# Attention scores as four 32-column tiles per key block, with each chunk's queries staged by DMA into two alternating buffers

A Trainium2 kernel in raw Bass, reviewed for correctness before it was run.

## The reference

~~~python
import numpy as np
import jax
import jax.numpy as jnp
def _softmax(x, axis=-1):
    return jax.nn.softmax(x, axis=axis)
def _gelu(x):
    return jax.nn.gelu(x, approximate=True)
def _silu(x):
    return jax.nn.silu(x)
def _sigmoid(x):
    return jax.nn.sigmoid(x)
def _layernorm(x, axis=-1, eps=1e-5):
    m = jnp.mean(x, axis=axis, keepdims=True)
    v = jnp.var(x, axis=axis, keepdims=True)
    return (x - m) / jnp.sqrt(v + eps)
def _scatter_add(tgt, idx, src, axis=0):
    return tgt.at[idx].add(src)
def _segment_sum(src, seg, n):
    return jax.ops.segment_sum(src, seg, n)
kernel_name = 'mk_conv_attn_hybrid_d2_conv_nchw128_1d9f73'
def setup_inputs(seed: int = 0):
    np.random.seed(seed)
    _w = jnp.asarray
    def _rec_inputs():
        import jax
        import jax.numpy as jnp
        _gk = jax.random.key(seed)
        x = -0.0005207 + 1.001 * jax.random.normal(jax.random.fold_in(_gk, 1), (4, 128, 64, 64), jnp.float32)
        return x
    x = _rec_inputs()
    def _L0_conv_setup():
        import jax, jax.numpy as jnp
        import numpy as np
        B, C, H, W = (4, 128, 64, 64)
        D_STATE, D_CONV, EXPAND = (16, 4, 2)
        D_INNER = EXPAND * C
        DT_RANK = (C + 15) // 16
        PS = 4
        L = H * W
        def _gelu(x):
            return jax.nn.gelu(x, approximate=False)
        def _dwconv2d(x, w, b):
            y = jax.lax.conv_general_dilated(x, w, (1, 1), 'SAME', dimension_numbers=('NCHW', 'OIHW', 'NCHW'), feature_group_count=x.shape[1])
            return y + b[None, :, None, None]
        key = jax.random.key(seed)
        k = jax.random.split(key, 16)
        n = lambda i, s, sc=0.02: jax.random.normal(k[i], s, jnp.float32) * sc
        A_log = jnp.log(jnp.broadcast_to(jnp.arange(1, D_STATE + 1, dtype=jnp.float32), (D_INNER, D_STATE)))
        return {'x': jax.random.normal(k[0], (B, C, H, W), jnp.float32), 'pe': n(1, (L, C), 0.02), 'norm_g': jnp.ones(C), 'norm_b': jnp.zeros(C), 'conv1_w': n(2, (C, 1, 3, 3), 0.1), 'conv1_b': jnp.zeros(C), 'ca1_w': n(3, (C // 4, C), 0.1), 'ca2_w': n(4, (C, C // 4), 0.1), 'conv2_w': n(5, (C, 1, 3, 3), 0.1), 'conv2_b': jnp.zeros(C), 'head_w': n(6, (1, C), 0.1), 'head_b': jnp.zeros(1), 'in_proj_w': n(7, (2 * D_INNER, C)), 'conv1d_w': n(8, (D_INNER, D_CONV), 0.2), 'conv1d_b': jnp.zeros(D_INNER), 'x_proj_w': n(9, (DT_RANK + 2 * D_STATE, D_INNER)), 'dt_proj_w': n(10, (D_INNER, DT_RANK), 0.5), 'dt_proj_b': jnp.full((D_INNER,), -4.6), 'A_log': A_log, 'D': jnp.ones(D_INNER), 'out_proj_w': n(11, (C, D_INNER))}
    _L0_conv_all = _L0_conv_setup()
    _L0_conv_in = {k: v for k, v in _L0_conv_all.items() if k in ('pe', 'norm_g', 'norm_b', 'conv1_w', 'conv1_b', 'ca1_w', 'ca2_w', 'conv2_w', 'conv2_b', 'head_w', 'head_b', 'in_proj_w', 'conv1d_w', 'conv1d_b', 'x_proj_w', 'dt_proj_w', 'dt_proj_b', 'A_log', 'D', 'out_proj_w', )}
    del _L0_conv_all
    def _L1_attn_setup():
        import jax, jax.numpy as jnp
        import numpy as np
        HEADS = 4
        DIM_HEAD = 32
        SCALE = 10.0
        EPS = 1e-12
        def l2norm_axis1(t):
            denom = jnp.clip(jnp.linalg.norm(t, ord=2, axis=1, keepdims=True), EPS)
            return t / denom
        key = jax.random.key(seed)
        k1, k2, k3 = jax.random.split(key, 3)
        B, N, C = (4, 4096, 128)
        dim = HEADS * DIM_HEAD
        x = jax.random.normal(k1, (B, N, C), dtype=jnp.float32)
        W_qkv = jax.random.normal(k2, (C, 3 * dim), dtype=jnp.float32) * (1.0 / np.sqrt(C))
        W_out = jax.random.normal(k3, (dim, C), dtype=jnp.float32) * (1.0 / np.sqrt(dim))
        b_out = jnp.zeros((C,), dtype=jnp.float32)
        return {'x': x, 'W_qkv': W_qkv, 'W_out': W_out, 'b_out': b_out}
    _L1_attn_all = _L1_attn_setup()
    _L1_attn_in = {k: v for k, v in _L1_attn_all.items() if k in ('W_qkv', 'W_out', 'b_out', )}
    del _L1_attn_all
    def _L1_ffn_setup():
        import jax, jax.numpy as jnp
        import numpy as np
        B, N, D, C, E, K = (8, 8192, 128, 128, 8, 2)
        key = jax.random.key(seed)
        k0, k1, k2 = jax.random.split(key, 3)
        x = jax.random.normal(k0, (B, N, D), dtype=jnp.float32)
        router_w = jax.random.normal(k1, (D, E), dtype=jnp.float32) * 0.05
        router_b = jnp.zeros((E,), dtype=jnp.float32)
        expert_w = jax.random.normal(k2, (E, D, C), dtype=jnp.float32) * (1.0 / np.sqrt(D))
        expert_b = jnp.zeros((E, C), dtype=jnp.float32)
        return {'x': x, 'router_w': router_w, 'router_b': router_b, 'expert_w': expert_w, 'expert_b': expert_b}
    _L1_ffn_all = _L1_ffn_setup()
    _L1_ffn_in = {k: v for k, v in _L1_ffn_all.items() if k in ('router_w', 'router_b', 'expert_w', 'expert_b', )}
    del _L1_ffn_all
    return {
        "x": x,
        "L0_conv_pe": _L0_conv_in["pe"],
        "L0_conv_norm_g": _L0_conv_in["norm_g"],
        "L0_conv_norm_b": _L0_conv_in["norm_b"],
        "L0_conv_conv1_w": _L0_conv_in["conv1_w"],
        "L0_conv_conv1_b": _L0_conv_in["conv1_b"],
        "L0_conv_ca1_w": _L0_conv_in["ca1_w"],
        "L0_conv_ca2_w": _L0_conv_in["ca2_w"],
        "L0_conv_conv2_w": _L0_conv_in["conv2_w"],
        "L0_conv_conv2_b": _L0_conv_in["conv2_b"],
        "L0_conv_head_w": _L0_conv_in["head_w"],
        "L0_conv_head_b": _L0_conv_in["head_b"],
        "L0_conv_in_proj_w": _L0_conv_in["in_proj_w"],
        "L0_conv_conv1d_w": _L0_conv_in["conv1d_w"],
        "L0_conv_conv1d_b": _L0_conv_in["conv1d_b"],
        "L0_conv_x_proj_w": _L0_conv_in["x_proj_w"],
        "L0_conv_dt_proj_w": _L0_conv_in["dt_proj_w"],
        "L0_conv_dt_proj_b": _L0_conv_in["dt_proj_b"],
        "L0_conv_A_log": _L0_conv_in["A_log"],
        "L0_conv_D": _L0_conv_in["D"],
        "L0_conv_out_proj_w": _L0_conv_in["out_proj_w"],
        "L1_attn_W_qkv": _L1_attn_in["W_qkv"],
        "L1_attn_W_out": _L1_attn_in["W_out"],
        "L1_attn_b_out": _L1_attn_in["b_out"],
        "L1_ffn_router_w": _L1_ffn_in["router_w"],
        "L1_ffn_router_b": _L1_ffn_in["router_b"],
        "L1_ffn_expert_w": _L1_ffn_in["expert_w"],
        "L1_ffn_expert_b": _L1_ffn_in["expert_b"],
    }
def reference(x, L0_conv_pe, L0_conv_norm_g, L0_conv_norm_b, L0_conv_conv1_w, L0_conv_conv1_b, L0_conv_ca1_w, L0_conv_ca2_w, L0_conv_conv2_w, L0_conv_conv2_b, L0_conv_head_w, L0_conv_head_b, L0_conv_in_proj_w, L0_conv_conv1d_w, L0_conv_conv1d_b, L0_conv_x_proj_w, L0_conv_dt_proj_w, L0_conv_dt_proj_b, L0_conv_A_log, L0_conv_D, L0_conv_out_proj_w, L1_attn_W_qkv, L1_attn_W_out, L1_attn_b_out, L1_ffn_router_w, L1_ffn_router_b, L1_ffn_expert_w, L1_ffn_expert_b):
    import jax
    import jax.numpy as jnp
    def _L0_conv_ref(x, pe, norm_g, norm_b, conv1_w, conv1_b, ca1_w, ca2_w, conv2_w, conv2_b, head_w, head_b, in_proj_w, conv1d_w, conv1d_b, x_proj_w, dt_proj_w, dt_proj_b, A_log, D, out_proj_w):
        import jax, jax.numpy as jnp
        import numpy as np
        B, C, H, W = (4, 128, 64, 64)
        D_STATE, D_CONV, EXPAND = (16, 4, 2)
        D_INNER = EXPAND * C
        DT_RANK = (C + 15) // 16
        PS = 4
        L = H * W
        def _gelu(x):
            return jax.nn.gelu(x, approximate=False)
        def _dwconv2d(x, w, b):
            y = jax.lax.conv_general_dilated(x, w, (1, 1), 'SAME', dimension_numbers=('NCHW', 'OIHW', 'NCHW'), feature_group_count=x.shape[1])
            return y + b[None, :, None, None]
        x_adapted = x
        feat = _gelu(_dwconv2d(x_adapted, conv1_w, conv1_b))
        ca = feat.mean((2, 3))
        ca = jax.nn.sigmoid(jnp.maximum(ca @ ca1_w.T, 0.0) @ ca2_w.T)
        feat = feat * ca[:, :, None, None]
        feat = _gelu(_dwconv2d(feat, conv2_w, conv2_b))
        scores = jax.nn.sigmoid(jnp.einsum('bchw,oc->bohw', feat, head_w)[:, 0] + head_b[0])
        pv = jnp.var(x_adapted, axis=1, ddof=1)
        final_scores = 0.7 * scores + 0.3 * jax.nn.sigmoid(pv * 10.0)
        Hp, Wp = (H // PS, W // PS)
        sm = final_scores.reshape(B, Hp, PS, Wp, PS).mean((2, 4)).reshape(B, Hp * Wp)
        idx = jnp.argsort(-sm, axis=1)
        p_y, p_x = (idx // Wp, idx % Wp)
        offs_y = jnp.repeat(jnp.arange(PS), PS)
        offs_x = jnp.tile(jnp.arange(PS), PS)
        pix_y = p_y[:, :, None] * PS + offs_y[None, None, :]
        pix_x = p_x[:, :, None] * PS + offs_x[None, None, :]
        order = (pix_y * W + pix_x).reshape(B, L)
        pe_re = pe[order]
        x_re = jnp.take_along_axis(x_adapted.reshape(B, C, L), jnp.broadcast_to(order[:, None, :], (B, C, L)), axis=2)
        x1 = x_re.transpose(0, 2, 1) + pe_re
        mu = x1.mean(-1, keepdims=True)
        var = ((x1 - mu) ** 2).mean(-1, keepdims=True)
        x1n = (x1 - mu) * jax.lax.rsqrt(var + 1e-05) * norm_g + norm_b
        xz = x1n @ in_proj_w.T
        xm, z = (xz[..., :D_INNER], xz[..., D_INNER:])
        xp = jnp.pad(xm.transpose(0, 2, 1), ((0, 0), (0, 0), (D_CONV - 1, 0)))
        xc = jax.lax.conv_general_dilated(xp, conv1d_w[:, None, :], (1,), 'VALID', dimension_numbers=('NCH', 'OIH', 'NCH'), feature_group_count=D_INNER)
        xc = jax.nn.silu(xc + conv1d_b[None, :, None]).transpose(0, 2, 1)
        dbc = xc @ x_proj_w.T
        dt_low = dbc[..., :DT_RANK]
        Bc = dbc[..., DT_RANK:DT_RANK + D_STATE]
        Cc = dbc[..., DT_RANK + D_STATE:]
        dt = jax.nn.softplus(dt_low @ dt_proj_w.T + dt_proj_b)
        A = -jnp.exp(A_log)
        dA = jnp.exp(dt[..., None] * A)
        dBx = dt[..., None] * Bc[:, :, None, :] * xc[..., None]
        def step(h, inp):
            dA_t, dBx_t, C_t = inp
            h = dA_t * h + dBx_t
            return (h, jnp.einsum('bds,bs->bd', h, C_t))
        h0 = jnp.zeros((B, D_INNER, D_STATE), xc.dtype)
        _, ys = jax.lax.scan(step, h0, (dA.transpose(1, 0, 2, 3), dBx.transpose(1, 0, 2, 3), Cc.transpose(1, 0, 2)))
        y = ys.transpose(1, 0, 2) + D * xc
        y = y * jax.nn.silu(z)
        out_m = y @ out_proj_w.T
        inv = jnp.argsort(order, axis=1)
        out_flat = jnp.take_along_axis(out_m.transpose(0, 2, 1), jnp.broadcast_to(inv[:, None, :], (B, C, L)), axis=2)
        return out_flat.reshape(B, C, H, W)
    def _L1_attn_ref(x, W_qkv, W_out, b_out):
        import jax, jax.numpy as jnp
        import numpy as np
        HEADS = 4
        DIM_HEAD = 32
        SCALE = 10.0
        EPS = 1e-12
        def l2norm_axis1(t):
            denom = jnp.clip(jnp.linalg.norm(t, ord=2, axis=1, keepdims=True), EPS)
            return t / denom
        B, N, C = x.shape
        qkv = jnp.einsum('bnc,ce->bne', x, W_qkv)
        q, k, v = jnp.split(qkv, 3, axis=-1)
        q = q.reshape(B, N, HEADS, DIM_HEAD)
        k = k.reshape(B, N, HEADS, DIM_HEAD)
        v = v.reshape(B, N, HEADS, DIM_HEAD)
        q = l2norm_axis1(q)
        k = l2norm_axis1(k)
        sim = jnp.einsum('bihd,bjhd->bhij', q, k) * SCALE
        attn = jax.nn.softmax(sim, axis=-1)
        out = jnp.einsum('bhij,bjhd->bhid', attn, v)
        out = out.transpose(0, 2, 1, 3).reshape(B, N, HEADS * DIM_HEAD)
        return jnp.einsum('bne,ec->bnc', out, W_out) + b_out
    def _L1_ffn_ref(x, router_w, router_b, expert_w, expert_b):
        import jax, jax.numpy as jnp
        import numpy as np
        B, N, D, C, E, K = (8, 8192, 128, 128, 8, 2)
        router_probs = jax.nn.softmax(x @ router_w + router_b, axis=-1)
        top_p, top_i = jax.lax.top_k(router_probs, K)
        top_p = top_p / jnp.sum(top_p, axis=-1, keepdims=True)
        expert_out = jnp.einsum('bnd,edc->bnec', x, expert_w) + expert_b
        gathered = jnp.take_along_axis(expert_out, top_i[..., None], axis=2)
        return jnp.einsum('bnk,bnkc->bnc', top_p, gathered)
    def _gn(v, G=32, eps=1e-5):
        B_, C_, H_, W_ = v.shape
        g = v.reshape(B_, G, C_ // G, H_, W_)
        m = jnp.mean(g, axis=(2, 3, 4), keepdims=True)
        s = jnp.var(g, axis=(2, 3, 4), keepdims=True)
        return ((g - m) / jnp.sqrt(s + eps)).reshape(v.shape)
    def _ln_c(v, eps=1e-6):
        m = jnp.mean(v, axis=1, keepdims=True)
        s = jnp.var(v, axis=1, keepdims=True)
        return (v - m) / jnp.sqrt(s + eps)
    def _ln_t(v, eps=1e-5):
        m = jnp.mean(v, axis=-1, keepdims=True)
        s = jnp.var(v, axis=-1, keepdims=True)
        return (v - m) / jnp.sqrt(s + eps)
    def _to_tokens(v):
        B_, C_, H_, W_ = v.shape
        return v.reshape(B_, C_, H_ * W_).transpose(0, 2, 1)
    def _from_tokens(t, like):
        B_, C_, H_, W_ = like.shape
        return t.transpose(0, 2, 1).reshape(B_, C_, H_, W_)
    x = x + _L0_conv_ref(_gn(x), L0_conv_pe, L0_conv_norm_g, L0_conv_norm_b, L0_conv_conv1_w, L0_conv_conv1_b, L0_conv_ca1_w, L0_conv_ca2_w, L0_conv_conv2_w, L0_conv_conv2_b, L0_conv_head_w, L0_conv_head_b, L0_conv_in_proj_w, L0_conv_conv1d_w, L0_conv_conv1d_b, L0_conv_x_proj_w, L0_conv_dt_proj_w, L0_conv_dt_proj_b, L0_conv_A_log, L0_conv_D, L0_conv_out_proj_w)
    t = _to_tokens(x)
    t = t + _L1_attn_ref(_ln_t(t), L1_attn_W_qkv, L1_attn_W_out, L1_attn_b_out)
    t = t + _L1_ffn_ref(_ln_t(t), L1_ffn_router_w, L1_ffn_router_b, L1_ffn_expert_w, L1_ffn_expert_b)
    x = _from_tokens(t, x)
    return x
_drawn_inputs = setup_inputs
def setup_inputs(seed=0):
    import zlib
    import numpy as np
    out = dict(_drawn_inputs(seed))
    spreads = {'L0_conv_norm_g': (1.0, 0.6),
     'L0_conv_norm_b': (0.0, 0.767),
     'L0_conv_conv1_b': (0.0, 0.8),
     'L0_conv_conv2_b': (0.0, 0.705),
     'L0_conv_conv1d_b': (0.0, 0.344),
     'L0_conv_dt_proj_b': (-4.599999904632568, 0.6),
     'L0_conv_D': (1.0, 0.6),
     'L1_attn_b_out': (0.0, 2.0),
     'L1_ffn_router_b': (0.0, 0.8),
     'L1_ffn_expert_b': (0.0, 2.0)}
    factors = {'L0_conv_pe': 8.0,
     'L0_conv_conv1_w': 7.561,
     'L0_conv_ca1_w': 8.0,
     'L0_conv_ca2_w': 8.0,
     'L0_conv_conv2_w': 8.0,
     'L0_conv_head_w': 6.744,
     'L0_conv_in_proj_w': 2.687,
     'L0_conv_conv1d_w': 2.942,
     'L0_conv_x_proj_w': 8.0,
     'L0_conv_dt_proj_w': 8.0,
     'L0_conv_A_log': 8.0,
     'L1_attn_W_qkv': 8.0,
     'L1_attn_W_out': 8.0,
     'L1_ffn_router_w': 3.178,
     'L1_ffn_expert_w': 2.786}
    for name, (base, spread) in spreads.items():
        noise = np.random.default_rng([zlib.crc32(name.encode()), seed]).standard_normal(out[name].shape)
        drawn = base * np.exp(spread * noise) if base else spread * noise
        out[name] = jnp.asarray(drawn.astype(out[name].dtype))
    for name, factor in factors.items():
        out[name] = (out[name] * factor).astype(out[name].dtype)
    return out
~~~

## The kernel before

This version passed the check below.

Parts that the change does not touch are left out, as marked.

~~~python
import numpy as np
import concourse.bass as bass
from concourse import mybir
from contextlib import ExitStack
F32, BF16, F16, I32 = mybir.dt.float32, mybir.dt.bfloat16, mybir.dt.float16, mybir.dt.int32
ALU, ACT, AX = mybir.AluOpType, mybir.ActivationFunctionType, mybir.AxisListType
B, C, H, W = 4, 128, 64, 64
L = H * W
PS = 4
NP_ = (H // PS) * (W // PS)
TT = NP_ // 128
OFF = PS * PS
NT = TT * OFF
DI, DS, DR, DC = 2 * C, 16, C // 16, 4
HD = DI // 128
CH = 512
NCH = L // CH
PW = W + 2
HEADS, DH = 4, 32
SCALE = 10.0
NE = 8
SPLIT = 4096.0
SAFE = 60.0
ARENA = 44032
# ... lines 25 to 31 left out
class Kernel:
    def __init__(self, nc, ctx, ins, out, batches=B):
# ... lines 34 to 36 left out
        def sb(name, shape, dt=F32):
            return ctx.enter_context(nc.sbuf_tensor(name, shape, dt))
# ... lines 39 to 73 left out
        self.ps = ctx.enter_context(nc.psum_tensor("ps", [128, 8 * CH], F32))
    def sem(self, name):
        if name not in self.sems:
            self.sems[name] = self.ctx.enter_context(self.nc.semaphore(name))
# ... lines 78 to 196 left out
def score_and_sort(k, b):
# ... lines 198 to 202 left out
    NG, PT, RG = 4, 4, H // 4
    S = k.small
# ... lines 205 to 229 left out
    def pair(i, g):
        return (NG * i + g) % 3
    def group(t, g):
        return t[:, g * RG * W:(g + 1) * RG * W].rearrange("p (h w) -> p h w", w=W)
    with nc.Block() as block:
# ... lines 235 to 339 left out
        def _(act):
# ... lines 341 to 352 left out
            for g in range(NG):
                act.wait_ge(taps_s, (NG + g + 1) * (9 - PT))
                act.activation(group(feat, g), group(feat, g), ACT.Gelu, scale=ca, bias=k.cols[:, C_B2:C_B2 + 1]).then_inc(gelu[1], 1)
            act.wait_ge(head, 1)
            act.wait_ge(stored, 32)
# ... lines 358 to 367 left out
        def _(pe):
            pe.wait_ge(gn_in, 1)
            pe.matmul(k.bank(0, 2), k.group[:, :, :].rearrange("p a b -> p (a b)"), g2, start=True, stop=True).then_inc(gn_sum, 1)
            pe.wait_ge(diag_s, 2 * PT)
            pe.wait_ge(xn, 1)
# ... lines 373 to 436 left out
XC_AT, SZ_AT, DBC_AT, XI_AT = 0, 8192, 16384, 20480
STEPS_AT = 33792
def halves(t):
    return t.rearrange("p (h n) -> p h n", h=HD)
class Steps:
    def __init__(self, k, dt_bank):
        self.k, self.dt_bank = k, dt_bank
        at = [STEPS_AT]
        def take(cols):
            at[0] += cols
            return k.at(at[0] - cols, cols)
        self.dt, self.u = [take(HD * CH) for _ in range(2)], [take(HD * CH) for _ in range(2)]
        self.ab, self.onep, self.rx = take(HD * CH), take(HD * CH), take(HD * CH)
# ... lines 450 to 462 left out
    def tensor_dt(self, pe, c):
        k = self.k
        for h in range(HD):
            last = pe.matmul(k.bank(self.dt_bank + h), k.dtw[:, h * 128:(h + 1) * 128], self.dbc[:, cols_of(c)], start=True, stop=True)
        last.then_inc(self.dt_mm, 1)
    def scalar_abs_exp(self, act, c):
# ... lines 469 to 483 left out
    def scalar_high(self, act, c, q):
        act.activation(self.pieces[q][0:96, :], self.dbc[0:96, cols_of(c)], ACT.Copy).then_inc(self.hi_s, 1)
    def scalar_middle(self, act, c, q):
        act.wait_ge(self.r_s, c + 1)
# ... lines 488 to 494 left out
    def pool_remainder(self, pool, c, q):
        self.pool_wait(pool, self.hi_s, c + 1)
        pool.tensor_tensor(self.rest[0:64, :], self.dbc[0:64, cols_of(c)], self.pieces[q][0:64, :], ALU.subtract).then_inc(self.r_s, 1)
    def pool_low(self, pool, c, q):
        self.pool_wait(pool, self.mid_s, c + 1)
        pool.tensor_tensor(self.pieces[q][0:32, :], self.rest[0:32, :], self.pieces[q][0:32, :], ALU.subtract).then_inc(self.pc_s, 1)
    def pool_softplus(self, pool, c, q, part):
# ... lines 502 to 508 left out
        if part == 2:
            self.pool_wait(pool, self.dt_s, c * 2 + 1)
            pool.tensor_tensor(halves(self.u[q]), halves(self.dt[q]), self.xc[:, :, cols_of(c)], ALU.mult).then_inc(self.dt_s, 1)
def project(k):
    steps = Steps(k, 5)
# ... lines 514 to 519 left out
    xi_mm, z_mm, xp_mm, xi_ev, z_ev, xp_ev, tap_s, xc_s = (k.sem(n) for n in (
        "xi_mm", "z_mm", "xproj_mm", "xi_ready", "z_ready", "dbc_ready", "taps_added", "xc_ready"))
    with nc.Block() as block:
        @block.tensor
        def _(pe):
            def xproj(c):
                pe.wait_ge(xc_s, c * HD + HD)
                pe.wait_ge(xp_ev, c + 1)
                for h in range(HD):
                    last = pe.matmul(k.bank(4), k.xpw[:, h, :], xc[:, h, cols_of(c)], start=h == 0, stop=h == HD - 1)
                last.then_inc(xp_mm, 1)
            def inproj(c):
                for h in range(HD):
                    pe.wait_ge(xi_ev, c * HD + (h + 1))
                    pe.matmul(k.bank(h), k.wx[:, h * 128:(h + 1) * 128], x1[:, cols_of(c)], start=True, stop=True).then_inc(xi_mm, 1)
                for h in range(HD):
                    pe.wait_ge(z_ev, c * HD + (h + 1))
                    pe.matmul(k.bank(2 + h), k.wz[:, h * 128:(h + 1) * 128], x1[:, cols_of(c)], start=True, stop=True).then_inc(z_mm, 1)
            inproj(0)
            for c in range(1, 4):
                inproj(c)
                xproj(c - 1)
                if c == 2:
                    pe.wait_ge(xp_ev, 2)
                    steps.tensor_dt(pe, 0)
            with pe.Fori(4, NCH) as c:
                inproj(c)
                xproj(c - 1)
            xproj(NCH - 1)
        @block.scalar
        def _(act):
            def keep_xi(c):
                for h in range(HD):
                    act.wait_ge(xi_mm, c * HD + (h + 1))
                    act.activation(xi[:, h, cols_of(c, CH, DC - 1)], k.bank(h), ACT.Copy).then_inc(xi_ev, 1)
            def silu_x(c):
                for h in range(HD):
                    act.wait_ge(tap_s, c * (HD * DC) + (HD * (DC - 1) + h + 1))
                    act.activation(xc[:, h, cols_of(c)], xc[:, h, cols_of(c)], ACT.Silu,
                                   bias=k.cols[:, C_CB + h:C_CB + h + 1]).then_inc(xc_s, 1)
            def silu_z(c):
                for h in range(HD):
                    act.wait_ge(z_mm, c * HD + (h + 1))
                    act.activation(sz[:, h, cols_of(c)], k.bank(2 + h), ACT.Silu).then_inc(z_ev, 1)
            def keep_dbc(c):
                act.wait_ge(xp_mm, c + 1)
                act.activation(dbc[:, cols_of(c)], k.bank(4), ACT.Copy).then_inc(xp_ev, 1)
            for s, n in ((xi_ev, HD), (z_ev, HD), (xp_ev, 1)):
                act.sem_inc(s, n)
            def body(c):
                keep_xi(c)
                silu_x(c - 1)
# ... lines 572 to 574 left out
            silu_z(0)
            body(1)
            act.wait_ge(xp_ev, 2)
            steps.scalar_high(act, 0, 0)
            body(2)
            steps.scalar_middle(act, 0, 0)
            body(3)
            k.ready_table(act, ACT.Exp, 1)
            steps.scalar_abs_exp(act, 0)
            steps.scalar_one_plus(act, 0)
            k.ready_table(act, ACT.Silu, 2)
            with act.Fori(4, NCH - 2) as c:
                body(c)
            steps.scalar_log(act, 0)
            body(NCH - 2)
            body(NCH - 1)
            silu_x(NCH - 1)
            keep_dbc(NCH - 1)
        @block.vector
        def _(dve):
            def convolve(c):
                dve.wait_ge(xi_ev, c * HD + (2 * HD))
                for t in range(DC):
                    for h in range(HD):
                        src, w, out = xi[:, h, cols_of(c, CH, t)], k.taps[:, h, t:t + 1], xc[:, h, cols_of(c)]
                        if t == 0:
                            dve.tensor_scalar(out, src, w, None, ALU.mult).then_inc(tap_s, 1)
# ... lines 602 to 605 left out
            dve.wait_ge(k.sem("xi_pad"), 1)
            with dve.Fori(0, 5) as c:
                convolve(c)
            steps.vector_rounding(dve, 0)
            with dve.Fori(5, NCH) as c:
                convolve(c)
        @block.gpsimd
# ... lines 613 to 621 left out
    k.clear()
def cols_of(c, n=CH, at=0):
    return slice(c * n + at, (c + 1) * n + at) if isinstance(c, int) else bass.ds(c * n + at, n)
def scan(k):
    nc = k.nc
# ... lines 627 to 637 left out
    def pooled(s):
        return s % 4 != 3
    NP = sum(pooled(s) for s in range(DS))
    NV = DS - NP
    def count(kind, c, s):
        n = NP if kind else NV
        if s < 0:
            return c * n + sum(pooled(i) == kind for i in range(s + DS + 1))
        return c * n + (n + sum(pooled(i) == kind for i in range(s + 1)))
    def chunks(body, eng):
        for q in range(2):
            body(q, q, True)
        with eng.Fori(1, NCH // 2 - 1) as cc:
            for q in range(2):
                body(cc * 2 + q, q, True)
        body(NCH - 2, 0, True)
        body(NCH - 1, 1, False)
    def first(c):
        return isinstance(c, int) and c == 0
    with nc.Block() as block:
        @block.tensor
        def _(pe):
            def total(c, s):
                pe.wait_ge(hp_s if pooled(s) else hv_s, count(pooled(s), c, s))
                if s == 0:
                    pe.wait_ge(fin_s, c + 1)
                    for h in range(HD):
                        pe.matmul(k.bank(6 + h), k.dmat[:, h, :], xc[:, h, cols_of(c)], start=True, stop=False)
                for h in range(HD):
                    last = pe.matmul(k.bank(6 + h), k.ident[:, :], halves(g[s % 4])[:, h, :], start=False, stop=s == DS - 1)
                last.then_inc(y_mm, 1)
            def body(c, q, more):
                pe.wait_ge(pc_s, c + 1)
                for s in range(DS):
# ... lines 672 to 677 left out
                    if s >= 4:
                        total(c, s - 4)
                    elif not first(c):
                        total(c - 1, s - 4 + DS)
                    if more and s == 0:
                        pe.wait_ge(rx_s, c * 2 + 2)
                        steps.tensor_dt(pe, c + 1)
            chunks(body, pe)
            for s in range(DS - 4, DS):
                total(NCH - 1, s)
        @block.scalar
        def _(act):
            def body(c, q, more):
                act.wait_ge(dt_s, c * 2 + 1)
                for s in range(DS):
# ... lines 693 to 708 left out
                    if more and s == 10:
                        steps.scalar_log(act, c + 1)
            chunks(body, act)
        @block.gpsimd
        def _(pool):
            def wait(sem, value):
                steps.pool_wait(pool, sem, value)
            def body(c, q, more):
                for s in range(DS):
                    wait(sc_s, c * (2 * DS) + (2 * s + 2 + 8))
# ... lines 719 to 733 left out
            pool.sem_inc(hp_s, NP)
            chunks(body, pool)
        @block.vector
        def _(dve):
# ... lines 738 to 743 left out
            def finish(c):
                dve.wait_ge(y_mm, c * DS + (DS + 4))
                dve.tensor_tensor(sz[:, :, cols_of(c)], k.bank(6, 2 * CH).rearrange("p (h n) -> p h n", h=HD), sz[:, :, cols_of(c)],
                                  ALU.mult).then_inc(fin_s, 1)
            def body(c, q, more):
                inject(c, q, 0)
                for s in range(DS):
# ... lines 751 to 768 left out
                    if more and s == 8:
                        steps.vector_rounding(dve, c + 1)
                    if s == 2 and not first(c):
                        finish(c - 1)
            dve.sem_inc(dbx_s, 2)
# ... lines 774 to 778 left out
            steps.credit_first(dve)
            chunks(body, dve)
            finish(NCH - 1)
    k.clear()
T_AT = 20480
def unsort(k, b):
# ... lines 785 to 788 left out
    t_ev = k.sem("tokens_ready")
    with nc.Block() as block:
        @block.sync
        def _(sp):
# ... lines 793 to 801 left out
        def _(pe):
            for i in range(NT):
                u, o = i // OFF, i % OFF
                for h in range(HD):
                    first = u * 128 * OFF + o
                    last = pe.matmul(k.ps[:, i * 128:(i + 1) * 128], y[:, h, first:first + 127 * OFF + 1:OFF], k.outw[:, h, :],
                                     start=h == 0, stop=h == HD - 1)
                if i % 4 == 3:
                    last.then_inc(o_mm, 1)
            pe.wait_ge(o_ev, NT // 4)
            for g in range(NT // 4):
                t, o4 = g // 4, g % 4
                for u in range(TT):
                    pe.matmul(k.bank(g), k.permt[:, u, t * 128:(t + 1) * 128], om[:, u * OFF * 128 + o4 * CH:u * OFF * 128 + (o4 + 1) * CH],
                              start=u == 0, stop=False)
                pe.wait_ge(xp_s, g + 1)
                for j in range(4):
                    last = pe.matmul(k.bank(g, 128, 128 * j), xp[:, g * CH + 128 * j:g * CH + 128 * j + 128], k.ident[:, :],
                                     start=False, stop=j == 3)
                last.then_inc(t_mm, 1)
        @block.scalar
# ... lines 823 to 839 left out
def normalize(k, dve, act, tn_at, x_at, eps):
    x, tn = k.at(x_at, L), k.at(tn_at, L)
    S = k.small
# ... lines 843 to 846 left out
    if act is not None:
        act.wait_ge(var_s, 1)
        act.activation(rs, rs, ACT.Sqrt).then_inc(std_s, 1)
        return
    for i in range(NT):
        dve.bn_aggr(mv[:, i, :], st[:, i, :]).then_inc(st_s, 1)
# ... lines 853 to 860 left out
TN_AT, TNT_AT = 24576, 28672
QF_AT, KF_AT, KH_AT, KL_AT, QH_AT, QL_AT = 0, 4096, 8192, 10240, 40960, 24576
QS_AT, KS_AT, V_AT, SUM_AT, RL_AT = 0, 32768, 16384, 26624, 43008
S_MV, S_SSQ, S_MAX, S_SC, S_U, S_PART, S_WARM = 0, 100, 102, 104, 106, 112, 149
def stack_heads(k, sp, to, high_at, low_at, high_groups, a, b, done):
    hi, lo = (k.at(at, L // 2).bitcast(F16) for at in (high_at, low_at))
    stack = k.at(to, 2 * L).bitcast(F16).rearrange("p (h n) -> p h n", h=HEADS)
    for g in range(4):
        src = hi if g in high_groups else lo
        for h in range(HEADS):
            sp.dma_start(stack[32 * g:32 * g + 32, h, a:b], src[32 * h:32 * h + 32, a:b]).then_inc(done, 16)
def qkv(k):
    nc = k.nc
    K_, Q_ = 0, 1
    tn, tnt = k.at(TN_AT, L), k.at(TNT_AT, L)
    full = [k.at(a, L) for a in (KF_AT, QF_AT)]
    square = [tn, k.at(12288, L)]
    hi = [k.at(a, L // 2).bitcast(F16) for a in (KH_AT, QH_AT)]
    lo = [k.at(a, L // 2).bitcast(F16) for a in (KL_AT, QL_AT)]
    v = k.at(V_AT, L)
    qstack = k.at(QS_AT, 2 * L).bitcast(F16).rearrange("p (h n) -> p h n", h=HEADS)
    q0_mm = k.sem("q0_mm")
    S = k.small
# ... lines 884 to 888 left out
    NG = NT // 4
    with nc.Block() as block:
        @block.tensor
        def _(pe):
            for i in range(NT):
                pe.wait_ge(tn_s, i + 1)
                last = pe.transpose(k.ps[:, i * 128:(i + 1) * 128], tn[:, i * 128:(i + 1) * 128], k.ident[:, :])
                if i % 4 == 3:
                    last.then_inc(tr, 1)
# ... lines 898 to 905 left out
            for g in range(NG):
                pe.wait_ge(sq_s, NCH + g + 1)
                for i in range(4 * g, 4 * g + 4):
                    last = pe.matmul(k.ps[:, i * 128:(i + 1) * 128], tnt[:, i * 128:(i + 1) * 128], k.wqkv[:, 2 * C:3 * C], start=True, stop=True)
                last.then_inc(vmm, 1)
            pe.wait_ge(split_s, 2)
            for h in range(HEADS):
                pe.wait_ge(vev, h + 1)
                for w, src in enumerate((hi[Q_], lo[Q_])):
# ... lines 915 to 920 left out
        def _(act):
# ... lines 922 to 935 left out
                        root(K_)
            root(Q_)
            for g in range(NG):
                act.wait_ge(vmm, g + 1)
                act.activation(v[:, g * CH:(g + 1) * CH], k.bank(g), ACT.Copy).then_inc(vev, 1)
            act.wait_ge(split_s, 3)
            for h in range(HEADS):
                act.wait_ge(q0_mm, h + 1)
                act.activation(qstack[:, h, 0:CH], k.bank(h), ACT.Copy).then_inc(k.sem("q0_stacked"), 1)
        @block.vector
        def _(dve):
            normalize(k, dve, None, TN_AT, T_AT, 1e-5)
            step = Chain(dve, k.sem("v_chain"))
            def split(m, a, b):
                step(dve.tensor_scalar(hi[m][:, a:b], full[m][:, a:b], sc[:, m:m + 1], None, ALU.mult))
                dve.scalar_tensor_tensor(lo[m][:, a:b], full[m][:, a:b], sc[:, m:m + 1], hi[m][:, a:b], ALU.mult, ALU.subtract)\
                    .then_inc(split_s, 1)
            for m in (K_, Q_):
                for c in range(NCH):
                    dve.wait_ge(sq_s, m * NCH + c + 1)
                    dve.reduce_max(part[:, 1, m, c:c + 1], square[m][:, c * CH:(c + 1) * CH], axis=AX.X).then_inc(k.sem("maxima"), 1)
                dve.wait_ge(k.sem("maxima"), (m + 1) * NCH)
                dve.reduce_sum(ssq[:, m:m + 1], part[:, 0, m, :], axis=AX.X).then_inc(ss_s, 1)
                step(dve.reduce_max(mx[:, m:m + 1], part[:, 1, m, :], axis=AX.X))
                s, x = sc[:, m:m + 1], mx[:, m:m + 1]
                dve.wait_ge(root_s, m + 1)
                step(dve.tensor_scalar(s, s, 1e-12, None, ALU.max))
                step(dve.reciprocal(s, s))
                step(dve.scalar_tensor_tensor(x, x, s, s, ALU.mult, ALU.mult))
                step(dve.tensor_scalar(s, s, SPLIT, None, ALU.mult))
                dve.wait_ge(kept, (m + 1) * NCH)
                if m == K_:
                    split(m, 0, L)
                else:
                    split(m, 0, CH)
                    split(m, CH, L)
            dve.tensor_tensor(u, mx[:, 0:1], mx[:, 1:2], ALU.mult).then_inc(root_s, 1)
            dve.wait_ge(umm, 1)
            dve.tensor_scalar(k.flag[0:1, 0:1], k.bank(4, 1)[0:1, :], (SAFE / SCALE) ** 2 / C, None, ALU.is_gt).then_inc(k.sem("flag"), 1)
        @block.sync
        def _(sp):
            sp.wait_ge(split_s, 1)
            stack_heads(k, sp, KS_AT, KH_AT, KL_AT, (0, 2), 0, L, stacked)
            sp.wait_ge(stacked, 4 * HEADS * 16)
    k.clear()
def attend(k):
    qs, ks = (k.at(a, 2 * L).bitcast(F16).rearrange("p (h n) -> p h n", h=HEADS) for a in (QS_AT, KS_AT))
    v, ao = k.at(V_AT, L), k.at(TNT_AT, L)
    probs = [k.at(8192 + i * 2 * CH, 2 * CH) for i in range(8)]
    acc = [k.at(SUM_AT + i * 2 * CH, 2 * CH) for i in range(2)]
    rl = k.at(RL_AT, CH)
    NJ, NPAIR = L // 128, 2 * (L // 128)
    s_mm, exp_s, pv_s, acc_s, l_mm, l_s, norm_s = (k.sem(n) for n in (
        "scores_mm", "probs_ready", "pv_mm", "probs_summed", "sums_mm", "sums_inverse", "chunk_normed"))
    O, LS = 6, 7
    group = [p % 3 for p in range(NPAIR - 1)] + [1]
    direct = [j for j in range(NJ) if j % 6 == 5]
    NA = NPAIR - 2 * len(direct)
    def summed(c, p):
        before, p = (0, p + NPAIR) if p < 0 else (NA, p)
        return c * NA + (before + sum(i // 2 not in direct for i in range(p + 1)))
    def tensor(pe):
        def ones_by(t, start, stop):
            for h in range(HEADS):
                last = pe.matmul(k.ps[32 * h:32 * h + 32, LS * CH:(LS + 1) * CH], k.ones[:, 0:32],
                                 t[h // 2][:, (h % 2) * CH:(h % 2 + 1) * CH], start=start, stop=stop, tile_position=(0, 32 * h))
            return last
        def weigh(c, j):
            pe.wait_ge(exp_s, c * NPAIR + (2 * j + 2 + 3))
            if j == 0:
                pe.wait_ge(norm_s, c + 1)
            if j in direct:
                ones_by([probs[(2 * j + a) % 8] for a in range(2)], j == direct[0], False)
            for h in range(HEADS):
                last = pe.matmul(k.ps[32 * h:32 * h + 32, O * CH:(O + 1) * CH], v[:, j * 128 + 32 * h:j * 128 + 32 * h + 32],
                                 probs[(2 * j + h // 2) % 8][:, (h % 2) * CH:(h % 2 + 1) * CH],
                                 start=j == 0, stop=j == NJ - 1, tile_position=(0, 32 * h))
            last.then_inc(pv_s, 1)
        def finish(c):
            pe.wait_ge(acc_s, summed(c, NPAIR - 1))
            ones_by(acc, False, True).then_inc(l_mm, 1)
        def body(c, first):
            for j in range(NJ):
                for a in range(2):
                    p = 2 * j + a
                    pe.wait_ge(exp_s, c * NPAIR + (p + (2 if p in (1, NPAIR - 1) else 1)))
                    for e in range(2):
                        h = 2 * a + e
                        last = pe.matmul(k.bank(2 * group[p] + e), ks[:, h, j * 128:(j + 1) * 128],
                                         qs[:, h, cols_of(c)], start=True, stop=True)
                    last.then_inc(s_mm, 1)
                    if p == 1 and not first:
                        weigh(c - 1, NJ - 1)
                    if p == 2 and not first:
                        finish(c - 1)
                if j in (3, 4):
                    weigh(c, 2 * j - 6)
                    weigh(c, 2 * j - 5)
                if j >= 5:
                    weigh(c, j - 1)
        body(0, True)
        pe.wait_ge(k.sem("q_rest"), 4 * HEADS * 16)
        with pe.Fori(1, NCH) as c:
            body(c, False)
        weigh(NCH - 1, NJ - 1)
        finish(NCH - 1)
    def scalar(act):
        act.sem_inc(exp_s, 3)
        k.ready_table(act, ACT.Exp, 1)
        with act.Fori(0, NCH) as c:
            for p in range(NPAIR):
                act.wait_ge(s_mm, c * NPAIR + (p + 1))
                act.wait_ge(pv_s, c * NJ + (p // 2 + 1))
                act.wait_ge(acc_s, summed(c, p - 8))
                act.activation(probs[p % 8], k.bank(2 * group[p], 2 * CH), ACT.Exp, scale=SCALE / SPLIT ** 2).then_inc(exp_s, 1)
    def vector(dve):
        dve.sem_inc(pv_s, 4)
        dve.sem_inc(acc_s, NA)
        dve.sem_inc(norm_s, 1)
        with dve.Fori(0, NCH) as c:
            for p in range(NPAIR):
                if p // 2 in direct:
                    continue
                dve.wait_ge(exp_s, c * NPAIR + (p + 1 + 3))
                if p < 2:
                    dve.tensor_copy(acc[p % 2], probs[p % 8]).then_inc(acc_s, 1)
                else:
                    dve.wait_ge(acc_s, summed(c, p) - 2)
                    dve.tensor_tensor(acc[p % 2], acc[p % 2], probs[p % 8], ALU.add).then_inc(acc_s, 1)
            dve.wait_ge(l_mm, c + 1)
            dve.reciprocal(rl, k.bank(LS)).then_inc(l_s, 1)
            dve.wait_ge(l_s, c + 1)
            dve.wait_ge(pv_s, c * NJ + (NJ + 4))
            dve.tensor_tensor(ao[:, bass.ds(c * CH, CH)], k.bank(O), rl, ALU.mult).then_inc(norm_s, 1)
    return tensor, scalar, vector
def attend_guarded(k):
    qs, ks = (k.at(a, 2 * L).bitcast(F16).rearrange("p (h n) -> p h n", h=HEADS) for a in (QS_AT, KS_AT))
    v, ao = k.at(V_AT, L), k.at(TNT_AT, L)
    probs = [k.at(8192 + i * 2 * CH, 2 * CH) for i in range(4)]
    mb = k.at(12288, HEADS * CH).rearrange("p (h n) -> p h n", h=HEADS)
    diag, mcol = k.at(14336, 128), k.small[:, 150:151]
    acc = [k.at(SUM_AT + i * 2 * CH, 2 * CH) for i in range(2)]
    rl = k.at(RL_AT, CH)
    NJ, NPAIR, NR = L // 128, 2 * (L // 128), HEADS * CH // 128
    row_mm, max_s, diag_s, spread_mm, mb_s, s_mm, shift_s, exp_s, pv_s, acc_s, l_mm, l_s, norm_s = (k.sem(n) for n in (
        "rows_mm", "max_ready", "diag_ready", "max_spread", "max_saved", "scores_mm", "shifted", "probs_ready", "pv_mm",
        "probs_summed", "sums_mm", "sums_inverse", "chunk_normed"))
    O, LS = 6, 7
    def tensor(pe):
        def weigh(c, j):
            pe.wait_ge(exp_s, c * NPAIR + (2 * j + 2))
            for h in range(HEADS):
                last = pe.matmul(k.ps[32 * h:32 * h + 32, O * CH:(O + 1) * CH], v[:, j * 128 + 32 * h:j * 128 + 32 * h + 32],
                                 probs[(2 * j + h // 2) % 4][:, (h % 2) * CH:(h % 2 + 1) * CH],
                                 start=j == 0, stop=j == NJ - 1, tile_position=(0, 32 * h))
            last.then_inc(pv_s, 1)
        pe.wait_ge(k.sem("q_rest"), 4 * HEADS * 16)
        with pe.Fori(0, NCH) as c:
            pe.wait_ge(norm_s, c + 1)
            for r in range(NR):
                h, i = r // 4, r % 4
                pe.wait_ge(mb_s, c * NR + (r + 1))
                for g in range(NCH):
                    last = pe.matmul(k.bank(g), qs[:, h, bass.ds(c * CH + 128 * i, 128)], ks[:, h, g * CH:(g + 1) * CH],
                                     start=True, stop=True)
                last.then_inc(row_mm, 1)
# ... lines 1102 to 1104 left out
            for j in range(NJ):
                for a in range(2):
                    p = 2 * j + a
                    pe.wait_ge(shift_s, c * NPAIR + (p + 1 if p >= 3 else 3))
                    for e in range(2):
                        h = 2 * a + e
                        last = pe.matmul(k.bank(2 * (p % 3) + e), ks[:, h, j * 128:(j + 1) * 128], qs[:, h, bass.ds(c * CH, CH)],
                                         start=True, stop=True)
                    last.then_inc(s_mm, 1)
# ... lines 1114 to 1116 left out
            pe.wait_ge(acc_s, c * NPAIR + NPAIR)
            for h in range(HEADS):
                last = pe.matmul(k.ps[32 * h:32 * h + 32, LS * CH:(LS + 1) * CH], k.ones[:, 0:32],
                                 acc[h // 2][:, (h % 2) * CH:(h % 2 + 1) * CH], start=True, stop=True, tile_position=(0, 32 * h))
            last.then_inc(l_mm, 1)
    def scalar(act):
        with act.Fori(0, NCH) as c:
            for p in range(NPAIR):
                act.wait_ge(shift_s, c * NPAIR + (p + 1 + 3))
                act.activation(probs[p % 4], probs[p % 4], ACT.Exp, scale=SCALE / SPLIT ** 2).then_inc(exp_s, 1)
    def vector(dve):
# ... lines 1128 to 1130 left out
        dve.sem_inc(norm_s, 1)
        with dve.Fori(0, NCH) as c:
            for r in range(NR):
                h, i = r // 4, r % 4
                dve.wait_ge(row_mm, c * NR + (r + 1))
                dve.reduce_max(mcol, k.ps[:, :], axis=AX.X).then_inc(max_s, 1)
                dve.wait_ge(max_s, c * NR + (r + 1))
                dve.tensor_scalar(diag, k.ident[:, :], mcol, None, ALU.mult).then_inc(diag_s, 1)
# ... lines 1139 to 1157 left out
                if p >= 1:
                    add(p - 1)
            add(NPAIR - 1)
            dve.wait_ge(l_mm, c + 1)
            dve.reciprocal(rl, k.bank(LS)).then_inc(l_s, 1)
            dve.wait_ge(l_s, c + 1)
            dve.wait_ge(pv_s, c * NJ + (NJ + 2))
            dve.tensor_tensor(ao[:, bass.ds(c * CH, CH)], k.bank(O), rl, ALU.mult).then_inc(norm_s, 1)
            dve.wait_ge(norm_s, c + 2)
    return tensor, scalar, vector
def attention_out(k):
    nc = k.nc
    t1, ao, ot = k.at(T_AT, L), k.at(TNT_AT, L), k.at(0, L)
    o_mm, o_ev, t_mm, t_s = k.sem("outproj_mm"), k.sem("outproj_ready"), k.sem("tokens_tr"), k.sem("tokens_ready")
    with nc.Block() as block:
        @block.tensor
        def _(pe):
            for c in range(NCH):
                pe.matmul(k.bank(c), k.wout[:, :], ao[:, cols_of(c)], start=True, stop=True).then_inc(o_mm, 1)
            for g in range(NT // 4):
                pe.wait_ge(o_ev, g + 1)
                for i in range(4):
                    at = g * CH + 128 * i
                    last = pe.transpose(k.bank(g, 128, 128 * i), ot[:, at:at + 128], k.ident[:, :])
                last.then_inc(t_mm, 1)
        @block.scalar
        def _(act):
            for c in range(NCH):
                act.wait_ge(o_mm, c + 1)
                act.activation(ot[:, cols_of(c)], k.bank(c), ACT.Identity, bias=k.cols[:, C_BO:C_BO + 1]).then_inc(o_ev, 1)
        @block.vector
        def _(dve):
            for g in range(NT // 4):
                dve.wait_ge(t_mm, g + 1)
                dve.tensor_tensor(t1[:, g * CH:(g + 1) * CH], t1[:, g * CH:(g + 1) * CH], k.bank(g), ALU.add).then_inc(t_s, 1)
                dve.wait_ge(t_s, g + 1)
                tile_stats(k, dve, g, TN_AT, T_AT)
    k.clear()
def attention(k):
    guarded, bounded = attend_guarded(k), attend(k)
    with k.nc.Block() as block:
        @block.sync
        def _(sp):
            stack_heads(k, sp, QS_AT, QH_AT, QL_AT, (0, 1), CH, L, k.sem("q_rest"))
            sp.wait_ge(k.sem("q_rest"), 4 * HEADS * 16)
        @block.tensor
        def _(pe):
            need = pe.value_load(k.flag[0:1, 0:1], min_val=0, max_val=1)
            with pe.If(need == 1):
                guarded[0](pe)
            with pe.Else():
                bounded[0](pe)
            pe.drain()
        @block.scalar
        def _(act):
            need = act.value_load(k.flag[0:1, 0:1], min_val=0, max_val=1)
            with act.If(need == 1):
                guarded[1](act)
            with act.Else():
                bounded[1](act)
            act.drain()
        @block.vector
        def _(dve):
            need = dve.value_load(k.flag[0:1, 0:1], min_val=0, max_val=1)
            with dve.If(need == 1):
                guarded[2](dve)
            with dve.Else():
                bounded[2](dve)
            dve.drain()
    k.clear()
    attention_out(k)
def ffn(k, b):
    nc = k.nc
    t1, tn, tnt, img = k.at(T_AT, L), k.at(TN_AT, L), k.at(0, L), k.at(X1_AT, L)
    E0 = 8192
    names = ("ex", "c1", "oh1", "e2", "oh2", "gate", "tmp")
    small = {n: k.at(E0 + i * 256, NT * NE).rearrange("p (i e) -> p i e", e=NE) for i, n in enumerate(names)}
    gpad = k.at(E0 + 2048, NT * 32).rearrange("p (i e) -> p i e", e=32)
    gt = k.at(E0 + 3072, 1024)
    lt = k.at(E0 + 8448, 2 * CH)
    cols = k.at(E0 + 4096, 256)
    m1, m2, den = (cols[:, i * NT:(i + 1) * NT] for i in range(3))
    prod = [k.at(E0 + 4352 + i * 1024, NE * C).rearrange("p (e c) -> p e c", e=NE) for i in range(4)]
    tn_s, tr, tr_ev, lg, lc, ex_s = (k.sem(n) for n in ("ln_done", "tr_done", "tnt_ready", "logits_mm", "logits_ready", "exp_done"))
    gp, gz, gtm, gte = (k.sem(n) for n in ("gates_ready", "gates_zero", "gates_tr", "gates_out"))
    emm, ml, hs, ts, fm, fe, out_s = (k.sem(n) for n in (
        "experts_mm", "weighted", "halved", "tile_added", "final_tr", "final_out", "stored"))
    NG = NT // 4
    def pair(i):
        return (i + 1) % 4
    def spread(col):
        return col.unsqueeze(2).broadcast_to([128, NT, NE])
    with nc.Block() as block:
        @block.tensor
        def _(pe):
            for i in range(NT):
                pe.wait_ge(tn_s, i + 1)
                last = pe.transpose(k.ps[:, i * 128:(i + 1) * 128], tn[:, i * 128:(i + 1) * 128], k.ident[:, :])
                if i % 4 == 3:
                    last.then_inc(tr, 1)
            for a in range(2):
                pe.wait_ge(tr_ev, 4 * a + 4)
                for q in range(4):
                    last = pe.matmul(k.bank(a)[32 * q:32 * q + 32, :], k.routw[:, :], tnt[:, cols_of(4 * a + q)],
                                     start=True, stop=True, tile_position=(0, 32 * q))
                last.then_inc(k.sem("logits_t"), 1)
            for a in range(2):
# ... lines 1265 to 1286 left out
            for g in range(NG):
                pe.wait_ge(ts, 2 * (4 * g + 4))
                for i in range(4):
                    at = g * CH + 128 * i
                    pe.matmul(k.bank(g, 128, 128 * i), k.expb[:, i, :], gt[:, g * 128:(g + 1) * 128], start=True, stop=False)
                    last = pe.matmul(k.bank(g, 128, 128 * i), t1[:, at:at + 128], k.ident[:, :], start=False, stop=True)
                last.then_inc(fm, 1)
        @block.scalar
# ... lines 1295 to 1371 left out
        def _(sp):
            with sp.If(b < B - 1):
                k.load_x(sp, (b + 1) % B, k.sem("x_in"))
            sp.wait_ge(fe, NG // 2)
# ... lines 1376 to 1379 left out
def program(nc, ins, out):
    with ExitStack() as ctx:
        k = Kernel(nc, ctx, ins, out)
        setup(k)
        with nc.Fori(0, B) as b:
            score_and_sort(k, b)
            project(k)
# ... lines 1387 to 1390 left out
            ffn(k, b)
        with nc.Block() as block:
            @block.sync
            def _(sp):
                sp.wait_ge(k.sem("stored"), 32)
TRANSPOSED = {
# ... lines 1397 to 1399 left out
def kernel(**inputs):
    import concourse.bacc as bacc
    from concourse.bass_utils import run_bass_kernel_spmd
    arrays = {n: np.ascontiguousarray(a) for n, a in inputs.items() if n not in TRANSPOSED.values()}
    arrays["x"] = arrays["x"].reshape(B, C, L)
    arrays["pe"] = arrays.pop("L0_conv_pe")
    for name, source in TRANSPOSED.items():
        arrays[name] = np.ascontiguousarray(np.asarray(inputs[source]).T)
    nc = bacc.Bacc("TRN2", target_bir_lowering=False, num_devices=1)
    ins = {n: nc.dram_tensor(n, a.shape, mybir.dt.from_np(a.dtype), kind="ExternalInput").ap() for n, a in arrays.items()}
    out = nc.dram_tensor("out", (B, C, L), F32, kind="ExternalOutput").ap()
    program(nc, ins, out)
    r = run_bass_kernel_spmd(nc, [arrays], core_ids=[0])
    return r.results[0]["out"].reshape(B, C, H, W)
~~~

## The change

The bounded attention path issues each score product as four matmuls on 32-column tiles of the array, each writing one PSUM quadrant of the same bank. The queries of chunks 1 to 7 no longer come from the full stack at a runtime offset. The sync engine copies them chunk by chunk into two fixed buffers in the dead `QL_AT` region, and the tensor engine alternates between these in a loop unrolled by two. Chunk 0 still reads `qs` directly.

~~~diff
--- before.py
+++ after.py
@@ -977,10 +977,13 @@
             sp.wait_ge(split_s, 1)
             stack_heads(k, sp, KS_AT, KH_AT, KL_AT, (0, 2), 0, L, stacked)
             sp.wait_ge(stacked, 4 * HEADS * 16)
     k.clear()
+def staged_queries(k):
+    return [k.at(QL_AT + i * 2 * CH, 2 * CH).bitcast(F16).rearrange("p (h n) -> p h n", h=HEADS) for i in range(2)]
 def attend(k):
     qs, ks = (k.at(a, 2 * L).bitcast(F16).rearrange("p (h n) -> p h n", h=HEADS) for a in (QS_AT, KS_AT))
+    q_now = staged_queries(k)
     v, ao = k.at(V_AT, L), k.at(TNT_AT, L)
     probs = [k.at(8192 + i * 2 * CH, 2 * CH) for i in range(8)]
     acc = [k.at(SUM_AT + i * 2 * CH, 2 * CH) for i in range(2)]
     rl = k.at(RL_AT, CH)
@@ -1013,17 +1016,19 @@
             last.then_inc(pv_s, 1)
         def finish(c):
             pe.wait_ge(acc_s, summed(c, NPAIR - 1))
             ones_by(acc, False, True).then_inc(l_mm, 1)
-        def body(c, first):
+        def body(c, queries, first):
             for j in range(NJ):
                 for a in range(2):
                     p = 2 * j + a
                     pe.wait_ge(exp_s, c * NPAIR + (p + (2 if p in (1, NPAIR - 1) else 1)))
                     for e in range(2):
                         h = 2 * a + e
-                        last = pe.matmul(k.bank(2 * group[p] + e), ks[:, h, j * 128:(j + 1) * 128],
-                                         qs[:, h, cols_of(c)], start=True, stop=True)
+                        for t in range(4):
+                            last = pe.matmul(k.ps[32 * t:32 * t + 32, (2 * group[p] + e) * CH:(2 * group[p] + e + 1) * CH],
+                                             ks[:, h, j * 128 + 32 * t:j * 128 + 32 * t + 32], queries[:, h, :],
+                                             start=True, stop=True, tile_position=(0, 32 * t))
                     last.then_inc(s_mm, 1)
                     if p == 1 and not first:
                         weigh(c - 1, NJ - 1)
                     if p == 2 and not first:
@@ -1032,12 +1037,16 @@
                     weigh(c, 2 * j - 6)
                     weigh(c, 2 * j - 5)
                 if j >= 5:
                     weigh(c, j - 1)
-        body(0, True)
-        pe.wait_ge(k.sem("q_rest"), 4 * HEADS * 16)
-        with pe.Fori(1, NCH) as c:
-            body(c, False)
+        def staged(c, i):
+            pe.wait_ge(k.sem("q_staged"), c * 16)
+            body(c, q_now[i], False)
+        body(0, qs[:, :, 0:CH], True)
+        with pe.Fori(0, NCH // 2 - 1) as cc:
+            staged(cc * 2 + 1, 1)
+            staged(cc * 2 + 2, 0)
+        staged(NCH - 1, 1)
         weigh(NCH - 1, NJ - 1)
         finish(NCH - 1)
     def scalar(act):
         act.sem_inc(exp_s, 3)
@@ -1199,8 +1208,14 @@
         @block.sync
         def _(sp):
             stack_heads(k, sp, QS_AT, QH_AT, QL_AT, (0, 1), CH, L, k.sem("q_rest"))
             sp.wait_ge(k.sem("q_rest"), 4 * HEADS * 16)
+            qs = k.at(QS_AT, 2 * L).bitcast(F16).rearrange("p (h n) -> p h n", h=HEADS)
+            for c in range(1, NCH):
+                if c >= 3:
+                    sp.wait_ge(k.sem("scores_mm"), (c - 1) * 2 * (L // 128))
+                sp.dma_start(staged_queries(k)[c % 2], qs[:, :, cols_of(c)]).then_inc(k.sem("q_staged"), 16)
+            sp.wait_ge(k.sem("q_staged"), 16 * (NCH - 1))
         @block.tensor
         def _(pe):
             need = pe.value_load(k.flag[0:1, 0:1], min_val=0, max_val=1)
             with pe.If(need == 1):
~~~

## The check

The check is the build for the chip, then a run in the instruction-level simulator with its race detector on. The run must end, and the outputs must be finite and agree with the reference within bounds. The ways it can end:

A. it passes
B. a data race: two accesses to the same memory (SBUF, PSUM or DRAM) that nothing orders, a PSUM bank conflict among them
C. a semaphore race: a wait that different increments can meet, or an increment or clear that is not ordered with a wait and can change what the wait sees
D. deadlock or hang: instructions wait on each other for ever, whether the build finds the cycle, the simulator stops, or the run times out
E. NaN or inf turns up in an output or on the way
F. wrong values: finite, but they differ from the reference by more than the check allows
G. a read of memory that was never written or still holds another tile's data, or an access out of bounds
H. the build refuses the kernel: no space, an operand or instruction that the hardware rules do not allow, or a check of the builder such as low-precision accumulation
I. the chip stops the program with an error

## The review, before the run

**Space.** `staged_queries` takes columns 24576–26623 (`QL_AT`, two buffers of 1024). `acc` starts at `SUM_AT` = 26624 and `t1` ends at 24576. `v`, `probs`, `qs`, `ks`, `ao` and `rl` lie elsewhere, so nothing overlaps. The old tenant, Q's low half, is last read by the `stack_heads` DMAs. SP waits for all 256 counts of `q_rest` before staging, so that reuse is safe.

**Shapes.** 1024 fp32 columns bitcast to 2048 fp16, giving `[128, 4, 512]`. This matches `qs[:, :, cols_of(c)]`. The source columns for c ≥ 1 are exactly those that `q_rest` covers.

**Matmul tiling.** Weights are `ks[:, h, j*128+32t : +32]`, the output is partitions 32t to 32t+31, and `tile_position=(0, 32*t)`. `weigh` already uses the same form. Each tile has `start=True, stop=True` in its own quadrant, so no `has_written` bits of another group are cleared. `s_mm` is incremented on the last of eight matmuls, which complete in program order. The count stays at 64 per chunk, and the arithmetic is unchanged.

**Trips.** Chunk 0 comes from `qs`. The loop has `NCH // 2 - 1` = 3 trips, covering (1,2), (3,4) and (5,6), and chunk 7 follows. Buffer index 1 for odd and 0 for even matches `c % 2` on SP.

**Write after read on the staging buffers.** DMA c overwrites the buffer of chunk c−2. SP waits for `scores_mm >= (c-1)*64`, meaning the scores of chunks 0 to c−2 are done. This is exact, and c = 1 and 2 have no earlier staged reader.

**Deadlock.** DMA 3 needs chunk 1's scores, which need `q_staged` 16 from DMA 1, already issued. DMA 7 needs 384, that is chunks up to 5, which need 80, also issued. In the guarded branch `scores_mm` also rises by 64 per chunk and nothing there waits on staging, so SP finishes there too.

**End of block.** SP waits for 112, the full total, before the block ends and `k.clear()` runs.

**Read after write on the staging buffers: the least trusted place.** PE runs `pe.wait_ge(k.sem("q_staged"), c * 16)`, and every staging DMA adds 16 to that one semaphore. The guard `if c >= 3` lets SP issue DMA 1 (buffer 1) and DMA 2 (buffer 0) back to back, with no wait on `q_staged` between them.

PE's wait for 16 is meant to say that DMA 1 has landed. The Trainium skill's DMA page says a DMA's 16 counts are posted by separate engines as each finishes, and that completion is not FIFO per issuing engine. Nine counts of DMA 1 and seven of DMA 2 make 16 while part of buffer 1 still holds old Q low halves.

The steady state does not close this. DMA 3 is issued after `scores_mm >= 128`, which proves only that PE passed the wait for 16. DMA 2 may still be in flight, so the wait for 32 can be filled by DMA 2 or DMA 3. The same holds at 48, 64, 80 and 96. Only the last wait, 112, equals everything issued.

In simulated time chunk 0's scores probably take far longer than both copies, so the values would likely be right. The race detector judges ordering, however, and these waits can be met by different increments. Elsewhere in the visible code, shared DMA semaphores are awaited at their full total: 256 for `stacked` and `q_rest`, 32 for `stored`. The visible old code therefore gives no sign that an intermediate wait would be accepted.

One semaphore per staging buffer would cure it. Each DMA into a buffer is issued only after PE has consumed the previous one there. Alternatively, SP could wait for `q_staged >= (c-1)*16` before issuing DMA c.

Chances: A 14%, B 9%, C 70%, D 2%, E 0.5%, F 1.5%, G 1%, H 1.5%, I 0.5%.

Forecast: C

## The result

The version failed with a semaphore race.

~~~text
SemaphoreRace: PE (I-13769) waits for semaphore $214 q_staged >= 16, which can be met by SP (I-6349) (incremented it to 16) and also by SP (I-6350) (incremented it to 32): on hardware the wait may pass after either.
~~~

## The repair

A later version passed the same check. Against the failing version:

~~~diff
--- before.py
+++ after.py
@@ -976,19 +976,19 @@
         def _(sp):
             sp.wait_ge(split_s, 1)
             stack_heads(k, sp, KS_AT, KH_AT, KL_AT, (0, 2), 0, L, stacked)
             sp.wait_ge(stacked, 4 * HEADS * 16)
     k.clear()
 def staged_queries(k):
     return [k.at(QL_AT + i * 2 * CH, 2 * CH).bitcast(F16).rearrange("p (h n) -> p h n", h=HEADS) for i in range(2)]
 def attend(k):
     qs, ks = (k.at(a, 2 * L).bitcast(F16).rearrange("p (h n) -> p h n", h=HEADS) for a in (QS_AT, KS_AT))
-    q_now = staged_queries(k)
+    q_now, staged_s = staged_queries(k), [k.sem("q_even_staged"), k.sem("q_odd_staged")]
     v, ao = k.at(V_AT, L), k.at(TNT_AT, L)
     probs = [k.at(8192 + i * 2 * CH, 2 * CH) for i in range(8)]
     acc = [k.at(SUM_AT + i * 2 * CH, 2 * CH) for i in range(2)]
     rl = k.at(RL_AT, CH)
     NJ, NPAIR = L // 128, 2 * (L // 128)
     s_mm, exp_s, pv_s, acc_s, l_mm, l_s, norm_s = (k.sem(n) for n in (
         "scores_mm", "probs_ready", "pv_mm", "probs_summed", "sums_mm", "sums_inverse", "chunk_normed"))
     O, LS = 6, 7
     group = [p % 3 for p in range(NPAIR - 1)] + [1]
@@ -1032,26 +1032,26 @@
                     if p == 1 and not first:
                         weigh(c - 1, NJ - 1)
                     if p == 2 and not first:
                         finish(c - 1)
                 if j in (3, 4):
                     weigh(c, 2 * j - 6)
                     weigh(c, 2 * j - 5)
                 if j >= 5:
                     weigh(c, j - 1)
-        def staged(c, i):
-            pe.wait_ge(k.sem("q_staged"), c * 16)
+        def staged(c, i, n):
+            pe.wait_ge(staged_s[i], n * 16)
             body(c, q_now[i], False)
         body(0, qs[:, :, 0:CH], True)
         with pe.Fori(0, NCH // 2 - 1) as cc:
-            staged(cc * 2 + 1, 1)
-            staged(cc * 2 + 2, 0)
-        staged(NCH - 1, 1)
+            staged(cc * 2 + 1, 1, cc + 1)
+            staged(cc * 2 + 2, 0, cc + 1)
+        staged(NCH - 1, 1, NCH // 2)
         weigh(NCH - 1, NJ - 1)
         finish(NCH - 1)
     def scalar(act):
         act.sem_inc(exp_s, 3)
         k.ready_table(act, ACT.Exp, 1)
         with act.Fori(0, NCH) as c:
             for p in range(NPAIR):
                 act.wait_ge(s_mm, c * NPAIR + (p + 1))
                 act.wait_ge(pv_s, c * NJ + (p // 2 + 1))
@@ -1203,24 +1203,26 @@
                 tile_stats(k, dve, g, TN_AT, T_AT)
     k.clear()
 def attention(k):
     guarded, bounded = attend_guarded(k), attend(k)
     with k.nc.Block() as block:
         @block.sync
         def _(sp):
             stack_heads(k, sp, QS_AT, QH_AT, QL_AT, (0, 1), CH, L, k.sem("q_rest"))
             sp.wait_ge(k.sem("q_rest"), 4 * HEADS * 16)
+            staged_s = [k.sem("q_even_staged"), k.sem("q_odd_staged")]
             qs = k.at(QS_AT, 2 * L).bitcast(F16).rearrange("p (h n) -> p h n", h=HEADS)
             for c in range(1, NCH):
                 if c >= 3:
                     sp.wait_ge(k.sem("scores_mm"), (c - 1) * 2 * (L // 128))
-                sp.dma_start(staged_queries(k)[c % 2], qs[:, :, cols_of(c)]).then_inc(k.sem("q_staged"), 16)
-            sp.wait_ge(k.sem("q_staged"), 16 * (NCH - 1))
+                sp.dma_start(staged_queries(k)[c % 2], qs[:, :, cols_of(c)]).then_inc(staged_s[c % 2], 16)
+            for i in range(2):
+                sp.wait_ge(staged_s[i], 16 * ((NCH - 1 + i) // 2))
         @block.tensor
         def _(pe):
             need = pe.value_load(k.flag[0:1, 0:1], min_val=0, max_val=1)
             with pe.If(need == 1):
                 guarded[0](pe)
             with pe.Else():
                 bounded[0](pe)
             pe.drain()
         @block.scalar
~~~

## Which parts matter

Each of these was run through the same check:

- only the part of the repair at lines 985 to 985 (from `q_now = staged_queries(k)`) of the failing version: failed with a semaphore race, as before
- only the part of the repair at lines 1212 to 1212 (from `qs = k.at(QS_AT, 2 * L).bitcast(F16).rearrange("p (h n) -> p h n", h=H`) of the failing version: failed with a semaphore race, as before
- the repair without its part at lines 1216 to 1217 (from `sp.dma_start(staged_queries(k)[c % 2], qs[:, :, cols_of(c)]).then_inc(`) of the failing version: deadlocked ("DeadlockException: Deadlock detected! / simulate(): machine quiescent with 6 timeline(s) still parked — deadlock: /   core 0 I-12586: parked on SemWait { wait: SyncWait { sync_type: semaphore, id: 210, ant_name: Some("sums_mm"), wait_mode: sem_ge_reg, wait_value: None, wait_reg: Some("DVE_tmp_12583") }, receive_overhead_ns: 7 }")

## Why

**The lines.** The sync engine stages chunks 1 to 7 with `sp.dma_start(staged_queries(k)[c % 2], qs[:, :, cols_of(c)]).then_inc(k.sem("q_staged"), 16)`. All seven copies increment one semaphore. The tensor engine waits part-way through that count with `pe.wait_ge(k.sem("q_staged"), c * 16)`.

**The order of events.** Trips c = 1 and c = 2 skip the guard `if c >= 3`. SP therefore issues the copy into buffer 1 and the copy into buffer 0 back to back, with no wait on `q_staged` between them. They are the first two increments of `q_staged`, to 16 and to 32. The third cannot come early: trip c = 3 waits for `scores_mm` to reach 2 × 64 = 128, which includes chunk 1's scores.

PE reaches `staged(cc * 2 + 1, 1)` on the loop's first trip with c = 1, so it waits for 1 × 16 = 16. Both copies can be in flight at that point, and either one's increment can satisfy the wait. This is the printed message: the wait for 16 "can be met by SP (I-6349)" and "also by SP (I-6350)". A pass filled only partly by copy 1's counts does not prove that buffer 1, which chunk 1 then reads, has landed.

The later waits up to 96 have the same weakness by the code; the last, for 112, asks for everything issued. When PE waits for 32, copies 2 and 3 may both be outstanding. The message names the wait for 16 alone, so no run shown judges the others.

**What removes it.** The repair gives each buffer its own semaphore. The increments become `.then_inc(staged_s[c % 2], 16)`, and PE waits with `pe.wait_ge(staged_s[i], n * 16)`. Each semaphore then has at most one outstanding copy on the bounded path:

- Copy 3 is issued after chunk 1's scores, so PE has already passed the odd wait for 16.
- Copy 4 is issued after chunk 2's scores, so PE has passed the even wait for 16.

The odd waits are 16, 32, 48 and 64 for chunks 1, 3, 5 and 7. The even waits are 16, 32 and 48 for chunks 2, 4 and 6. The closing waits are 16 × (7 // 2) = 48 and 16 × (8 // 2) = 64, which are the full totals. This is a cure: reaching a count now proves that the buffer about to be read has landed.

**What the part runs decide.** Line 985 alone and line 1212 alone only name the new semaphores, and each run failed as before. They are needed but do nothing by themselves.

Leaving out lines 1216–1217 moves PE's waits to `staged_s` while SP still increments `q_staged`. After `body(0, ...)` PE stops at the odd wait for 16, which nothing raises. The printed waiter is on `sums_mm`, at `dve.wait_ge(l_mm, c + 1)`. Its increment is PE's `finish(c - 1)`, inside the next chunk's body and so after the wait where PE is stuck. SP is likewise held at c = 3, because chunk 1's scores never come. Wait side and increment side must therefore move together. The opposite half, new increments with old waits, was not run.

The four-tile matmuls and the choice of the `QL_AT` region play no part; the repair leaves both alone.

**Not settled.** The message comes from the bounded branch, since PE waits on `q_staged` only there. In the guarded branch PE never waits on staging, so nothing visible orders copy 1 before copy 3 into the same buffer, even after the repair. The data is not read there.

## On a chip

It could do harm: the Trainium skill's DMA page says that a DMA's 16 counts come from engines finishing separately, and reports stale reads on trn2 when two DMAs in flight shared one semaphore. Chunk 1 could then multiply by partly landed queries and give wrong finite scores with no error. By the code both copies are issued once the query stack is complete, and chunk 0's work can run beside them, so the harm depends on timing that nothing shown measures.

## The review in hindsight

The forecast of C was right, and so was the place. The deciding step was reading the guard against the semaphore: "The guard `if c >= 3` lets SP issue DMA 1 (buffer 1) and DMA 2 (buffer 0) back to back, with no wait on `q_staged` between them." The first wait, for 16, is the one that the tool named.

The review also set likely timing apart from proven order. It judged that the values would probably be right and still did not let the wait pass. Its first proposed cure, one semaphore per buffer, is the repair that passed. Its second, having SP wait for `(c-1)*16` before each copy, was not run.

There is one small gap. The reason given for the cure, "Each DMA into a buffer is issued only after PE has consumed the previous one there", holds on the bounded path only. In the guarded branch PE consumes nothing from the staging buffers, and two copies into one buffer are left unordered. The review noted that SP finishes there but not this.

## What to carry to other kernels

When a change streams DMAs through alternating buffers, count how many can be outstanding on one semaphore at each wait. If a wait asks for less than everything that may have been issued, and nothing orders those DMAs' completions, a different DMA can satisfy it. Give each buffer its own semaphore, and check that the next DMA into a buffer is issued only after the reader has passed the wait for the previous one and has finished reading that buffer. Move waits and increments together, since moving only the waits deadlocked here.
